# A change to a kernel

A Trainium2 kernel in Tile for eight cores. Each change is traced through the code before it is run; then its result is given, and at the end why.

## The inputs

From the reference program:

~~~python
kernel_name = 'mk_vit_tower_d1_tok_img256_r4_f80869'
~~~

The reference program's inputs, by name, type and shape, before any split over the cores:

~~~text
x: bfloat16 [16, 1, 224, 224]
L0_tok_W: bfloat16 [64, 64]
L0_tok_b: bfloat16 [64]
L0_attn_W_ih: bfloat16 [64, 64]
L0_attn_W_hh: bfloat16 [64, 64]
L0_attn_b_ih: bfloat16 [64]
L0_attn_b_hh: bfloat16 [64]
L0_ffn_gate_w: bfloat16 [64, 16]
L0_ffn_gate_b: bfloat16 [16]
L0_ffn_w1: bfloat16 [16, 64, 128]
L0_ffn_b1: bfloat16 [16, 128]
L0_ffn_w2: bfloat16 [16, 128, 64]
L0_ffn_b2: bfloat16 [16, 64]
L0_ffn_gamma: bfloat16 [64]
L0_ffn_beta: bfloat16 [64]
~~~

## The kernel

This version passes the check below.

~~~python
from contextlib import ExitStack
import ml_dtypes
import numpy as np
import concourse.bass as bass
from concourse import mybir
F32 = mybir.dt.float32
BF16 = mybir.dt.bfloat16
F16 = mybir.dt.float16
ACTF = mybir.ActivationFunctionType
ALU = mybir.AluOpType
PSUM = bass.MemoryType.PSUM
T, E = 16, 16
CH = [(0, 4), (4, 4), (8, 4), (12, 4)]
EPS = 1e-5
def input_shard_spec():
    return {"x": (None, None, ("core_a", "core_b"), "hbm")}
def _constants():
    q = np.zeros((64, 64), np.float64)
    for m in range(63):
        q[m, : m + 1] = 1.0
        q[m, m + 1] = -(m + 1)
        q[m] /= np.sqrt((m + 1) * (m + 2))
    qt = q.T
    c = np.zeros((128, 6, 128), np.float64)
    c[:64, 0, :64] = qt
    c[:64, 0, 64:] = qt
    c[64, 0, 63] = 1.0
    c[64, 0, 127] = 1.0
    c[:, 1, :] = np.eye(128)
    for j in range(2):
        s = slice(64 * j, 64 * j + 64)
        c[64 * j : 64 * j + 63, 2, j] = 1.0 / 64
        c[64 * j : 64 * j + 64, 2, 2 + j] = 1.0 / 64
        c[s, 3, s] = qt
        c[s, 4, s] = q
        c[s, 5, :64] = np.eye(64)
        c[s, 5, 64:] = np.eye(64)
    return c.reshape(128, 768).astype(np.float16)
def _selectors():
    c = np.zeros((68, 17, 128), np.float16)
    for j in range(2):
        for e in range(17):
            c[17 * j + e, e, 64 * j : 64 * j + 63] = 1.0
            c[34 + 17 * j + e, e, 64 * j + 63] = 1.0
    return c.reshape(68, 17 * 128)
def kernel(tc, ins, outs):
    with tc.manual_schedule():
        _body(tc, ins, outs)
def _body(tc, ins, outs):
    nc = tc.nc
    out = outs[0]
    PE, ACT, DVE, POOL, SP = nc.tensor, nc.scalar, nc.vector, nc.gpsimd, nc.sync
    cdram = nc.inline_tensor(_constants(), name="kconst")
    sdram = nc.inline_tensor(_selectors(), name="ksel")
    idram = nc.inline_tensor(np.eye(128).astype(ml_dtypes.bfloat16), name="kident")
    plan = []
    def at(t, fn, *a, **k):
        plan.append((t, len(plan), lambda: fn(*a, **k)))
    def run():
        for _, _, fn in sorted(plan, key=lambda p: p[:2]):
            fn()
    with ExitStack() as ctx:
        pool = ctx.enter_context(tc.tile_pool(name="sb", bufs=1))
        wk = ctx.enter_context(tc.tile_pool(name="wk", bufs=2))
        ps = ctx.enter_context(tc.tile_pool(name="ps", bufs=1, space=PSUM))
        dp = ctx.enter_context(tc.tile_pool(name="dp", bufs=1, space=bass.MemoryType.DRAM))
        def sb(shape, dt, name):
            return pool.tile(shape, dt, name=name)
        def bank(name, tag, shape=(128, 512), dt=F32):
            return ps.tile(list(shape), dt, name=name, tag=tag, bufs=4 if tag == "z" else 1)
        def mm(o, lhsT, rhs, start, stop):
            PE.matmul(o, lhsT=lhsT, rhs=rhs, start=start, stop=stop, skip_group_check=True)
        def mm1(o, lhsT, rhs):
            PE.matmul(o, lhsT=lhsT, rhs=rhs, start=True, stop=True)
        xin = sb([112, 8, 112], BF16, "xin")
        identb = sb([128, 128], BF16, "identb")
        cstA = sb([128, 3, 128], F16, "cstA")
        cstB = sb([128, 3, 128], F16, "cstB")
        sel = sb([68, 17, 128], F16, "sel")
        W = sb([64, 2, 64], BF16, "W")
        Wih = sb([64, 64], BF16, "Wih")
        Whh = sb([64, 2, 64], BF16, "Whh")
        bcol = sb([65, 1], BF16, "bcol")
        bhc = sb([128, 1], BF16, "bhc")
        boc = sb([128, 1], BF16, "boc")
        gamb = sb([128, 1], BF16, "gamb")
        w1r = sb([65, 16, 128], BF16, "w1r")
        gwr = sb([64, 16], BF16, "gwr")
        gbr = sb([98, 16], BF16, "gbr")
        w2r = sb([128, 16, 64], BF16, "w2r")
        b2r = sb([128, 2, 64], BF16, "b2r")
        def two(name):
            return ins[name][:, :].unsqueeze(1).broadcast_to([64, 2, 64])
        def col(name):
            return ins[name][:].unsqueeze(1)
        dum = sb([1, 2], F32, "dum")
        nhalf = sb([98, 4], F32, "nhalf")
        WqB = sb([128, 128], F16, "WqB")
        WTB = sb([128, 128], BF16, "WTB")
        WhhB = sb([128, 128], BF16, "WhhB")
        WihB = sb([128, 128], F16, "WihB")
        gqB = sb([128, 32], F16, "gqB")
        GG = [sb([98, 2, 128], F16, f"GG{k}") for k in range(2)]
        c3 = cdram[:, :].rearrange("p (s c) -> p s c", s=6)
        SP.dma_start(out=xin[:], in_=ins["x"][:, 0].rearrange("t (i p) w -> (t i) p w", p=8))
        ACT.dma_start(out=cstA[:], in_=c3[:, 0:3])
        DVE.memset(dum[:, 0:1], 0.0)
        ACT.activation(out=dum[:, 1:2], in_=dum[:, 0:1], func=ACTF.Tanh)
        SP.dma_start(out=W[:], in_=two("L0_tok_W"))
        for t_ in (WqB, WihB, WhhB, WTB, gqB, b2r):
            DVE.memset(t_[:], 0.0)
        DVE.memset(bcol[64:65, :], 1.0)
        POOL.dma_start(out=bcol[0:64, :], in_=col("L0_tok_b"))
        SP.dma_start(out=Wih[:], in_=ins["L0_attn_W_ih"][:, :])
        SP.dma_start(out=Whh[:], in_=two("L0_attn_W_hh"))
        POOL.dma_start(out=bhc[0:64, :], in_=col("L0_attn_b_ih"))
        POOL.dma_start(out=bhc[64:128, :], in_=col("L0_attn_b_hh"))
        SP.dma_start(out=cstB[:], in_=c3[:, 3:6])
        SP.dma_start(out=w2r[:], in_=ins["L0_ffn_w2"].rearrange("e f h -> f e h"))
        SP.dma_start(out=w1r[0:64], in_=ins["L0_ffn_w1"].rearrange("e h f -> h e f"))
        SP.dma_start(out=w1r[64:65], in_=ins["L0_ffn_b1"][:, :].unsqueeze(0))
        SP.dma_start(out=gwr[:], in_=ins["L0_ffn_gate_w"][:, :])
        SP.dma_start(out=gbr[:], in_=ins["L0_ffn_gate_b"][:].unsqueeze(0).broadcast_to([98, 16]))
        SP.dma_start(out=sel[:], in_=sdram[:, :].rearrange("p (s c) -> p s c", s=17))
        SP.dma_start(out=b2r[34:50, 0, :], in_=ins["L0_ffn_b2"][:, :])
        SP.dma_start(out=b2r[51:67, 1, :], in_=ins["L0_ffn_b2"][:, :])
        for j in (0, 64):
            SP.dma_start(out=gamb[j : j + 64, :], in_=col("L0_ffn_gamma"))
        SP.dma_start(out=boc[0:64, :], in_=col("L0_ffn_beta"))
        SP.dma_start(out=boc[64:128, :], in_=col("L0_tok_b"))
        SP.dma_start(out=identb[:], in_=idram[:, :])
        POOL.memset(nhalf[:], -0.5)
        for k in range(2):
            POOL.memset(GG[k][:], 0.0)
            POOL.memset(GG[k][:, :, 50:51], 1.0)
            POOL.memset(GG[k][:, :, 67:68], 1.0)
        C1, IDH = cstA[:, 0, :], cstA[:, 1, :]
        V12, V3 = cstA[:, 2, 0:2], cstA[:, 2, 2:4]
        QTB, QB, DUP = cstB[:, 0, :], cstB[:, 1, :], cstB[:, 2, :]
        Wd = W[:].rearrange("d a k -> d (a k)")
        Whd = Whh[:].rearrange("d a k -> d (a k)")
        def blk(dst, src, w=64, e1=DVE.tensor_copy, e2=DVE.tensor_copy):
            e1(out=dst[0:64, 0:w], in_=src[0:64])
            e2(out=dst[64:128, w : 2 * w], in_=src[64:128])
        xp = sb([112, 7, 2, 8, 8], BF16, "xp")
        xT = sb([128, T, 7, 7], BF16, "xT")
        ihT = sb([64, 64], BF16, "ihT")
        S = {}
        def xp_copy(a, cp):
            cp(
                out=xp[:, :, a],
                in_=xin[:].rearrange("n p (j a q) -> n j a p q", a=2, q=8)[:, :, a],
            )
        def wq():
            S["wq"] = bank("wq", "y0")
            mm1(S["wq"][:, 0:64], Wd, C1[0:64, 0:64])
            blk(WqB, S["wq"][:, 0:64])
        def transposes(h):
            j0, j1 = ((0, 4), (4, 7))[h]
            S["xt", h] = bank(f"xt{h}", "z", (128, 4, 112))
            for j in range(j0, j1):
                mm1(
                    S["xt", h][:, j - j0, :], xp[:, j].rearrange("n a p q -> n (a p q)"),
                    IDH[0:112, 0:112],
                )
        def xT_copy(h, t0, t1, cp):
            j0, j1 = ((0, 4), (4, 7))[h]
            src = S["xt", h][:, 0 : j1 - j0, 7 * t0 : 7 * t1]
            cp(
                out=xT[:, t0:t1, :, j0:j1].rearrange("k t i j -> k (t i) j"),
                in_=src.rearrange("k j n -> k n j"),
            )
        def wih_a():
            S["wi"] = bank("wi", "y1")
            mm1(S["wi"][0:64, 0:64], Wih[:], IDH[0:64, 0:64])
            ACT.copy(out=ihT[:], in_=S["wi"][0:64, 0:64])
        def wih_b():
            S["wh"] = bank("wh", "y0")
            mm1(S["wh"][:, 0:64], C1[0:64, :], ihT[:])
            mm1(S["wh"][:, 64:128], Whd, IDH[0:64, 0:64])
            blk(WihB, S["wh"][:, 0:64])
            blk(WhhB, S["wh"][:, 64:128])
        def xTs(t0, n):
            return xT[:, t0 : t0 + n].rearrange("k t i j -> k (t i j)")
        at(2.8, wq)
        at(2.81, xp_copy, 0, DVE.tensor_copy)
        at(2.82, xp_copy, 1, ACT.copy)
        at(3.2, transposes, 0)
        at(3.5, transposes, 1)
        at(3.6, xT_copy, 0, 0, 4, DVE.tensor_copy)
        at(3.7, xT_copy, 1, 0, 4, ACT.copy)
        at(4.2, xT_copy, 0, 4, 16, DVE.tensor_copy)
        at(4.3, xT_copy, 1, 4, 16, ACT.copy)
        at(4.5, wih_a)
        at(5.0, wih_b)
        def var_mm(sq, var_w, v_ps, n):
            for k in range(n):
                mm1(v_ps[:, 2 * k : 2 * k + 2], sq[:, 98 * k : 98 * k + 98], var_w)
        def eps_add(v_ps, n, name):
            vs = wk.tile([98, 2 * n], F32, name=f"vs{name}", tag=f"vs{n}")
            DVE.tensor_scalar(out=vs[:], in0=v_ps, scalar1=EPS, scalar2=None, op0=ALU.add)
            return vs
        def rsqrt(vs, n, name, dt):
            rs = wk.tile([98, 2 * n], dt, name=f"rs{name}", tag=f"rs{n}{dt}")
            POOL.tensor_tensor(out=rs[:], in0=vs[:], in1=nhalf[:, 0 : 2 * n], op=ALU.pow)
            return rs
        def spread(rs, b_ps, n):
            for k in range(n):
                for j in range(2):
                    mm1(
                        b_ps[64 * j : 64 * j + 64, 98 * k : 98 * k + 98],
                        rs[:, 2 * k + j : 2 * k + j + 1].broadcast_to([98, 64]), IDH[0:98, 0:98],
                    )
        u1 = [sb([128, 196], F16, f"u1_{g}") for g in range(4)]
        def bias_q(o, n):
            return (o, C1[0:65, :], bcol[:].broadcast_to([65, n]))
        def ln1(g, t):
            def h_mm():
                S["h", g] = bank(f"h{g}", "z", (128, 196))
                mm(*bias_q(S["h", g][:], 196), True, False)
                mm(S["h", g][:], WqB[:], xTs(4 * g, 4), False, True)
            def square():
                S["sq", g] = wk.tile([128, 196], BF16, name=f"sqa{g}", tag="sq")
                ACT.activation(out=S["sq", g][:], in_=S["h", g][:], func=ACTF.Square)
            def v1_copy():
                S["v1", g] = wk.tile([128, 196], F32, name=f"v1_{g}", tag=f"v1_{g}", bufs=1)
                DVE.tensor_copy(out=S["v1", g][:], in_=S["h", g][:])
            def var():
                S["vb", g] = bank(f"vb{g}", "m")
                var_mm(S["sq", g], V12, S["vb", g][0:98, 0:4], 2)
            def eps():
                S["vs", g] = eps_add(S["vb", g][0:98, 0:4], 2, f"a{g}")
            def pw():
                S["rs", g] = rsqrt(S["vs", g], 2, f"a{g}", F16)
            def spr():
                S["sp", g] = bank(f"sp{g}", "z", (128, 196))
                spread(S["rs", g], S["sp", g], 2)
            def mul():
                DVE.tensor_tensor(out=u1[g][:], in0=S["v1", g][:], in1=S["sp", g][:], op=ALU.mult)
            def x_part():
                if g % 2 == 0:
                    S["rnn", g // 2] = bank(f"rnn{g // 2}", "r", (128, 8, 49))
                    mm(
                        S["rnn", g // 2][:].rearrange("k t n -> k (t n)"), DUP,
                        bhc[:].broadcast_to([128, 392]), True, False,
                    )
                dst = S["rnn", g // 2][:, 4 * (g % 2) : 4 * (g % 2) + 4].rearrange("k t n -> k (t n)")
                mm(dst, WihB[:], u1[g][:], False, False)
            at(t, h_mm)
            at(t + 0.35, square)
            at(t + 0.4, v1_copy)
            at(t + 0.7, var)
            at(t + 0.95, eps)
            at(t + 1.15, pw)
            at(t + 2.3, spr)
            at(t + 2.65, mul)
            return x_part
        T_LN = 4.1
        T_R = 7.3
        SR = 0.52
        xpart = [ln1(g, T_LN + 1.05 * g) for g in range(4)]
        for g in range(4):
            at(max(T_LN + 1.05 * g + 3.05, T_R + 8 * SR * (g // 2) - 0.25), xpart[g])
        R = [sb([128, n, 49], F16, f"R{c}") for c, (t0, n) in enumerate(CH)]
        where = [(c, t - t0) for c, (t0, n) in enumerate(CH) for t in range(t0, t0 + n)]
        def rnn_step(t):
            dst = S["rnn", t // 8][:, t % 8, :]
            if t:
                c, tl = where[t - 1]
                mm(dst, WhhB[:], R[c][:, tl, :], False, True)
            c, tl = where[t]
            ACT.activation(out=R[c][:, tl, :], in_=dst, func=ACTF.Tanh)
        for t in range(T):
            at(T_R + SR * t, rnn_step, t)
        w1q = sb([128, 16, 128], F16, "w1q")
        gbf = sb([98, 4, 16], F32, "gbf")
        w2c = sb([128, 16, 64], BF16, "w2c")
        b2c = sb([128, 2, 64], F32, "b2c")
        b2h = sb([128, 128], F16, "b2h")
        gamf = sb([128, 1], F32, "gamf")
        def w1_prep(k):
            p_ = bank(f"w1p{k}", "z")
            mm1(p_[:], C1[0:65, :], w1r[:, 4 * k : 4 * k + 4, :].rearrange("h e f -> h (e f)"))
            DVE.tensor_scalar(
                out=w1q[:, 4 * k : 4 * k + 4, :].rearrange("h e f -> h (e f)"), in0=p_[:],
                scalar1=0.5, scalar2=None, op0=ALU.mult,
            )
        def gq_prep():
            p_ = bank("gqp", "y1")
            mm1(p_[:, 0:16], C1[0:64, :], gwr[:])
            blk(gqB, p_[:, 0:16], 16)
            POOL.tensor_copy(out=gbf[:], in_=gbr[:].unsqueeze(1).broadcast_to([98, 4, 16]))
        def center(dst, src, n, name):
            s_ = sb([128, n], F32, f"cs{name}")
            DVE.reduce_sum(out=s_[:], in_=src, axis=mybir.AxisListType.X)
            POOL.tensor_scalar(out=s_[:], in0=s_[:], scalar1=1.0 / 64, scalar2=None, op0=ALU.mult)
            POOL.tensor_tensor(
                out=dst, in0=src, in1=s_[:].unsqueeze(2).broadcast_to([128, n, 64]), op=ALU.subtract
            )
        def w2_prep():
            center(w2c[:], w2r[:], 16, "w2")
        def b2_prep():
            center(b2c[:], b2r[:], 2, "b2")
            POOL.tensor_scalar(
                out=b2h[:], in0=b2c[:].rearrange("k a h -> k (a h)"), scalar1=0.5, scalar2=None,
                op0=ALU.mult,
            )
            POOL.tensor_copy(out=gamf[:], in_=gamb[:])
        def wt_prep():
            p_ = bank("wtp", "y0")
            mm1(p_[:, 0:64], Wd, IDH[0:64, 0:64])
            blk(WTB, p_[:, 0:64])
        at(T_R + 0.3, gq_prep)
        for k in range(4):
            at(T_R + 0.5 + 0.7 * k, w1_prep, k)
        at(T_R + 3.4, w2_prep)
        at(T_R + 6.0, b2_prep)
        at(T_R + 5.0, wt_prep)
        v16 = [sb([128, 49 * n], F16, f"v16_{c}") for c, (t0, n) in enumerate(CH)]
        gT = [sb([128, 49 * n], F16, f"gT{c}") for c, (t0, n) in enumerate(CH)]
        gB, gdr = {}, {}
        for c, (t0, n) in enumerate(CH):
            if c:
                gB[c] = sb([128, 17, 49 * n], F16, f"gB{c}")
                gdr[c] = dp.tile([68, 49 * n], F16, name=f"gdr{c}")
        def gate(c, t):
            t0, n = CH[c]
            cw, nk = 49 * n, n // 2
            G = 2 * nk
            L = {}
            gg = GG[c % 2]
            sc = gg[:, 0:nk, 0:34].rearrange("n k (a e) -> n k a e", a=2)
            gp = gg[:, 0:nk, 34:68].rearrange("n k (a e) -> n k a e", a=2)
            def q_mm():
                L["q"] = bank(f"q{c}", "y1" if c == 1 else "m")
                L["qp"], L["vp"] = L["q"][:, 0:cw], L["q"][0:98, 200 : 200 + G]
                mm(*bias_q(L["qp"], cw), True, False)
                mm(L["qp"], WqB[:], xTs(t0, n), False, False)
                mm(L["qp"], QTB, R[c][:].rearrange("k t n -> k (t n)"), False, True)
            def v_copy():
                DVE.tensor_copy(out=v16[c][:], in_=L["qp"])
            def square():
                L["sq"] = wk.tile([128, cw], BF16, name=f"sqb{c}", tag="sqb")
                DVE.tensor_tensor(out=L["sq"][:], in0=v16[c][:], in1=v16[c][:], op=ALU.mult)
            def var():
                for k in range(nk):
                    mm1(
                        L["q"][0:98, 256 + 32 * k : 288 + 32 * k], v16[c][:, 98 * k : 98 * k + 98],
                        gqB[:],
                    )
                var_mm(L["sq"], V12, L["vp"], nk)
            def eps():
                L["vs"] = eps_add(L["vp"], nk, f"b{c}")
            def pw():
                L["rs"] = rsqrt(L["vs"], nk, f"b{c}", F32)
                L["rs4"] = L["rs"][:].rearrange("n (k a) -> n k a", k=nk)
            def rs_col():
                POOL.tensor_copy(out=sc[:, :, :, 16], in_=L["rs4"])
            def scale():
                L["lr"] = wk.tile([98, G, 16], F32, name=f"lr{c}", tag="lr")
                DVE.tensor_tensor(
                    out=L["lr"][:],
                    in0=L["q"][0:98, 256 : 256 + 16 * G].rearrange("n (g e) -> n g e", g=G),
                    in1=L["rs"][:].unsqueeze(2).broadcast_to([98, G, 16]), op=ALU.mult,
                )
            def bias():
                L["lg"] = wk.tile([98, G, 16], F32, name=f"lg{c}", tag="lg")
                DVE.tensor_tensor(out=L["lg"][:], in0=L["lr"][:], in1=gbf[:, 0:G], op=ALU.add)
            def top():
                L["mx"] = wk.tile([98, G, 8], F32, name=f"mx{c}", tag="mx")
                for k in range(G):
                    DVE.max(out=L["mx"][:, k, :], in_=L["lg"][:, k, :])
            def mean():
                L["sm"] = wk.tile([98, G], F32, name=f"sm{c}", tag="sm")
                DVE.tensor_tensor(
                    out=L["sm"][:], in0=L["mx"][:, :, 0], in1=L["mx"][:, :, 1], op=ALU.add
                )
            def mask():
                L["mk"] = wk.tile([98, G, 16], F32, name=f"mk{c}", tag="mk")
                DVE.tensor_tensor(
                    out=L["mk"][:], in0=L["lg"][:],
                    in1=L["mx"][:, :, 1:2].broadcast_to([98, G, 16]), op=ALU.is_ge,
                )
            def diff():
                L["dl"] = wk.tile([98, G, 16], F32, name=f"dl{c}", tag="dl")
                DVE.scalar_tensor_tensor(
                    out=L["dl"][:], in0=L["sm"][:].unsqueeze(2).broadcast_to([98, G, 16]),
                    scalar=-0.5, in1=L["lg"][:], op0=ALU.mult, op1=ALU.add,
                )
            def tanh():
                L["th"] = wk.tile([98, G, 16], F32, name=f"th{c}", tag="th")
                ACT.activation(out=L["th"][:], in_=L["dl"][:], func=ACTF.Tanh)
            def plain():
                for a in range(2):
                    DVE.scalar_tensor_tensor(
                        out=gp[:, :, a, 0:16],
                        in0=L["th"][:].rearrange("n (k a) e -> n k a e", a=2)[:, :, a, :],
                        scalar=1.0, in1=L["mk"][:].rearrange("n (k a) e -> n k a e", a=2)[:, :, a, :],
                        op0=ALU.add, op1=ALU.mult,
                    )
            def scaled():
                DVE.tensor_tensor(
                    out=sc[:, :, :, 0:16], in0=gp[:, :, :, 0:16],
                    in1=L["rs4"].unsqueeze(3).broadcast_to([98, nk, 2, 16]), op=ALU.mult,
                )
            def trans():
                L["t"] = bank(f"t{c}", "m", (128, cw))
                for k in range(nk):
                    mm1(L["t"][:, 98 * k : 98 * k + 98], gg[:, k, :], IDH[0:98, 0:98])
            def g_copy():
                ACT.copy(out=gT[c][:], in_=L["t"][:])
            def put():
                SP.dma_start(out=gdr[c][:], in_=gT[c][0:68, :])
            def get(j):
                for r0, r1, d0, d1 in ((17 * j, 17 * j + 17, 0, 63), (34 + 17 * j, 51 + 17 * j, 63, 64)):
                    SP.dma_start(
                        out=gB[c][64 * j + d0 : 64 * j + d1].rearrange("p e n -> p (e n)"),
                        in_=gdr[c][r0:r1, :].rearrange("e n -> (e n)").unsqueeze(0)
                        .broadcast_to([d1 - d0, 17 * cw]),
                    )
            for dt, fn in (
                (0.27, q_mm), (0.65, v_copy), (1.0, square), (1.25, var), (1.45, eps), (1.65, pw),
                (2.8, rs_col), (2.75, scale), (3.0, bias), (3.2, top), (3.6, mean), (3.7, mask),
                (3.85, diff), (4.05, tanh), (4.35, plain), (4.65, scaled), (4.9, trans), (5.25, g_copy),
            ):
                at(t + dt, fn)
            if c:
                at(t + 5.6, put)
                at(t + 7.6, get, 0)
                at(t + 7.65, get, 1)
        def moe(c, t, P, tx):
            t0, n = CH[c]
            cw = 49 * n
            ge = 392 // cw
            NG = 16 // ge
            L = {}
            def xs_alloc():
                L["xs"] = wk.tile([128, 17, cw], F16, name=f"xs{c}", tag=f"xs{n}")
            def xs_psum(e0, ne):
                b_ = bank(f"gb{c}_{e0}", "z", (128, ge, cw))
                for e in range(ne):
                    mm1(b_[:, e], sel[:, e0 + e, :], gT[c][0:68, :])
                DVE.tensor_tensor(
                    out=L["xs"][:, e0 : e0 + ne, :],
                    in0=v16[c][:].unsqueeze(1).broadcast_to([128, ne, cw]), in1=b_[:, 0:ne], op=ALU.mult,
                )
            def xs_sbuf(e0, ne):
                DVE.tensor_tensor(
                    out=L["xs"][:, e0 : e0 + ne, :],
                    in0=v16[c][:].unsqueeze(1).broadcast_to([128, ne, cw]),
                    in1=gB[c][:, e0 : e0 + ne, :], op=ALU.mult,
                )
            def first(p):
                if p == 0:
                    L["y"] = [bank(f"y{c}_{r}", f"y{r}", (128, cw)) for r in range(2)]
                L["z", p] = [bank(f"z{c}_{p}_{j}", "z", (128, ge, cw)) for j in range(2)]
                for el in range(ge):
                    e = ge * p + el
                    for j in range(2):
                        for f in range(2):
                            mm(
                                L["z", p][j][64 * f : 64 * f + 64, el],
                                w1q[64 * j : 64 * j + 64, e, 64 * f : 64 * f + 64],
                                L["xs"][64 * j : 64 * j + 64, e, :], True, True,
                            )
            def evac(p, j):
                h_ = wk.tile([128, ge * cw], BF16, name=f"h{c}_{p}_{j}", tag="h", bufs=8)
                L["h", p, j] = h_
                hd = h_[:].rearrange("f (e n) -> f e n", e=ge)
                if j == 1 and p % 2 == 1:
                    DVE.tensor_relu(out=hd, in_=L["z", p][j][:])
                else:
                    ACT.activation(out=hd, in_=L["z", p][j][:], func=ACTF.Relu)
            def second(p):
                for el in range(ge):
                    e = ge * p + el
                    for j in range(2):
                        for r in range(2):
                            mm(
                                L["y"][r][64 * j : 64 * j + 64, :],
                                w2c[64 * r : 64 * r + 64, e, :],
                                L["h", p, j][64 * r : 64 * r + 64, el * cw : (el + 1) * cw],
                                e == 0, e == 15 and r == 1,
                            )
            def rest():
                mm(L["y"][0][:], b2h[:], gT[c][:], False, False)
                mm(L["y"][0][:], QB, L["xs"][:, 16, :], False, True)
            if c == 0:
                at(tx, xs_alloc)
                for p in range(NG):
                    at(tx + max(0, p - 1) * P, xs_psum, ge * p, ge)
                at(tx + NG * P, xs_psum, 16, 1)
            else:
                at(tx, xs_alloc)
                for p in range(NG):
                    ne = ge if p < NG - 1 else ge + 1
                    at(tx + (p + 0.5) * P, xs_sbuf, ge * p, ne)
            for p in range(NG):
                at(t + p * P, first, p)
                at(t + p * P + 0.4, evac, p, 0)
                at(t + p * P + 0.41, evac, p, 1)
                at(t + (p + 2) * P + 0.05, second, p)
            at(t + (NG + 1) * P + 0.1, rest)
            return L
        mine = [sb([98, n // 2, 128], BF16, f"mine{c}") for c, (t0, n) in enumerate(CH)]
        recv = [[sb([14, 8, 896], BF16, f"recv{c}_{k}") for k in range(n // 2)] for c, (t0, n) in enumerate(CH)]
        def finish(c, t, M, cc):
            t0, n = CH[c]
            cw, nk = 49 * n, n // 2
            L = {}
            def res():
                L["b"] = bank(f"ob{c}", "r")
                L["hr"], L["vp"] = L["b"][:, 256 : 256 + cw], L["b"][0:98, 200 : 200 + 2 * nk]
                mm(L["hr"], DUP, boc[:].broadcast_to([128, cw]), True, False)
                mm(L["hr"], WTB[:], xTs(t0, n), False, False)
                mm(L["hr"], IDH, R[c][:].rearrange("k t n -> k (t n)"), False, True)
            def half():
                L["y1"] = wk.tile([128, cw], F32, name=f"y1_{c}", tag="y1")
                ACT.copy(out=L["y1"][:], in_=M["y"][1][:])
            def total():
                L["yy"] = wk.tile([128, cw], F32, name=f"yy{c}", tag="yy")
                DVE.tensor_tensor(out=L["yy"][:], in0=L["y1"][:], in1=M["y"][0][:], op=ALU.add)
            def square():
                L["sq"] = wk.tile([128, cw], BF16, name=f"sqc{c}", tag="sqc")
                ACT.activation(out=L["sq"][:], in_=L["yy"][:], func=ACTF.Square)
            def var():
                var_mm(L["sq"], V3, L["vp"], nk)
            def eps():
                L["vs"] = eps_add(L["vp"], nk, f"c{c}")
            def pw():
                L["rs"] = rsqrt(L["vs"], nk, f"c{c}", F16)
            def spr():
                spread(L["rs"], L["b"][:, 0:cw], nk)
            def norm():
                L["t1"] = wk.tile([128, cw], F32, name=f"t1{c}", tag="t1")
                DVE.scalar_tensor_tensor(
                    out=L["t1"][:], in0=L["yy"][:], scalar=gamf[:, 0:1], in1=L["b"][:, 0:cw],
                    op0=ALU.mult, op1=ALU.mult,
                )
            def add():
                L["o"] = wk.tile([128, cw], BF16, name=f"o{c}", tag="o")
                DVE.tensor_tensor(out=L["o"][:], in0=L["t1"][:], in1=L["hr"], op=ALU.add)
            def trans():
                L["op"] = bank(f"op{c}", "r", (98, nk, 128), BF16)
                for k in range(nk):
                    PE.transpose(L["op"][:, k, :], L["o"][:, 98 * k : 98 * k + 98], identb[:])
            def m_copy():
                ACT.copy(out=mine[c][:], in_=L["op"][:])
            def send():
                L["inc"] = 0
                for k in range(nk):
                    L["inc"] += cc.remote_dma_broadcast_einops(
                        recv[c][k][:], mine[c][:, k, :], remote_sem=cc.sems[c],
                        repeat="R (p j) f -> S p R (j f)", sizes={"j": 7},
                    )
            def store():
                cc.wait_inc(cc.sems[c], L["inc"], acquire=[r[:] for r in recv[c]])
                for k in range(nk):
                    for tl in range(2):
                        (SP, ACT)[tl].dma_start(
                            out=out[t0 + 2 * k + tl].rearrange("(a i b j) d -> i a (b j d)", a=4, i=7, b=2),
                            in_=recv[c][k][7 * tl : 7 * tl + 7].rearrange("i (a b) f -> i a (b f)", a=4),
                        )
            for dt, fn in (
                (-0.5, res), (0.0, half), (0.35, total), (0.75, square), (1.1, var), (1.35, eps),
                (1.5, pw), (2.6, spr), (2.95, norm), (3.3, add), (3.6, trans), (3.95, m_copy),
                (4.3, send), (6.5, store),
            ):
                at(t + dt, fn)
        with tc.collective(
            replica_groups=[list(range(8))], shared_outs=[r[:] for rc in recv for r in rc], sems=len(CH)
        ) as cc:
            P = 0.72
            tm = 0
            for c, (t0, n) in enumerate(CH):
                tg = max(T_R + SR * (t0 + n - 1), (0, 0, 16.4, 21.8)[c])
                gate(c, tg)
                ready = tg + 6.3 if c == 0 else tg + 11.2
                tm = max(ready, tm)
                NG = 16 // (392 // (49 * n))
                M = moe(c, tm, P, tm - 0.9 if c == 0 else max(tm - NG * P * 0.75, tg + 10.5))
                finish(c, tm + (NG + 2.3) * P, M, cc)
                tm += NG * P
            run()
~~~

## The check

Each version is built for the chip and then run in the instruction-level simulator with its race detector on. The run must end, and the outputs must be finite and agree with the reference within bounds. A version can fail by a data race, a semaphore race, a deadlock, NaN or inf, wrong values, a read of memory that it has not written, or a refusal by the build. The simulator fills memory that was never written with NaN and refuses most reads of bytes that still belong to an earlier tile. Tile gives a tile its slot at its first write; tiles of one tag take their slots in the order in which the code first writes them, while other ready work may be reordered; a deadlock over slots is found when the kernel is built.

## Change 1, to the kernel above

~~~diff
--- before.py
+++ after.py
@@ -115,10 +115,10 @@
         SP.dma_start(out=Whh[:], in_=two("L0_attn_W_hh"))
         POOL.dma_start(out=bhc[0:64, :], in_=col("L0_attn_b_ih"))
         POOL.dma_start(out=bhc[64:128, :], in_=col("L0_attn_b_hh"))
+        SP.dma_start(out=w1r[0:64], in_=ins["L0_ffn_w1"].rearrange("e h f -> h e f"))
+        SP.dma_start(out=w1r[64:65], in_=ins["L0_ffn_b1"][:, :].unsqueeze(0))
         SP.dma_start(out=cstB[:], in_=c3[:, 3:6])
         SP.dma_start(out=w2r[:], in_=ins["L0_ffn_w2"].rearrange("e f h -> f e h"))
-        SP.dma_start(out=w1r[0:64], in_=ins["L0_ffn_w1"].rearrange("e h f -> h e f"))
-        SP.dma_start(out=w1r[64:65], in_=ins["L0_ffn_b1"][:, :].unsqueeze(0))
         SP.dma_start(out=gwr[:], in_=ins["L0_ffn_gate_w"][:, :])
         SP.dma_start(out=gbr[:], in_=ins["L0_ffn_gate_b"][:].unsqueeze(0).broadcast_to([98, 16]))
         SP.dma_start(out=sel[:], in_=sdram[:, :].rearrange("p (s c) -> p s c", s=17))
@@ -175,24 +175,24 @@
             mm1(S["wi"][0:64, 0:64], Wih[:], IDH[0:64, 0:64])
             ACT.copy(out=ihT[:], in_=S["wi"][0:64, 0:64])
         def wih_b():
-            S["wh"] = bank("wh", "y0")
+            S["wh"] = bank("wh", "y1")
             mm1(S["wh"][:, 0:64], C1[0:64, :], ihT[:])
             mm1(S["wh"][:, 64:128], Whd, IDH[0:64, 0:64])
             blk(WihB, S["wh"][:, 0:64])
             blk(WhhB, S["wh"][:, 64:128])
         def xTs(t0, n):
             return xT[:, t0 : t0 + n].rearrange("k t i j -> k (t i j)")
-        at(2.8, wq)
         at(2.81, xp_copy, 0, DVE.tensor_copy)
-        at(2.82, xp_copy, 1, ACT.copy)
-        at(3.2, transposes, 0)
-        at(3.5, transposes, 1)
-        at(3.6, xT_copy, 0, 0, 4, DVE.tensor_copy)
-        at(3.7, xT_copy, 1, 0, 4, ACT.copy)
-        at(4.2, xT_copy, 0, 4, 16, DVE.tensor_copy)
+        at(2.82, xp_copy, 1, DVE.tensor_copy)
+        at(2.9, wq)
+        at(3.3, transposes, 0)
+        at(3.6, transposes, 1)
+        at(3.9, xT_copy, 0, 0, 4, DVE.tensor_copy)
+        at(4.1, xT_copy, 1, 0, 4, ACT.copy)
+        at(4.15, xT_copy, 0, 4, 16, DVE.tensor_copy)
         at(4.3, xT_copy, 1, 4, 16, ACT.copy)
-        at(4.5, wih_a)
-        at(5.0, wih_b)
+        at(4.35, wih_a)
+        at(5.5, wih_b)
         def var_mm(sq, var_w, v_ps, n):
             for k in range(n):
                 mm1(v_ps[:, 2 * k : 2 * k + 2], sq[:, 98 * k : 98 * k + 98], var_w)
@@ -214,7 +214,7 @@
         u1 = [sb([128, 196], F16, f"u1_{g}") for g in range(4)]
         def bias_q(o, n):
             return (o, C1[0:65, :], bcol[:].broadcast_to([65, n]))
-        def ln1(g, t):
+        def ln1(g):
             def h_mm():
                 S["h", g] = bank(f"h{g}", "z", (128, 196))
                 mm(*bias_q(S["h", g][:], 196), True, False)
@@ -239,28 +239,26 @@
                 DVE.tensor_tensor(out=u1[g][:], in0=S["v1", g][:], in1=S["sp", g][:], op=ALU.mult)
             def x_part():
                 if g % 2 == 0:
-                    S["rnn", g // 2] = bank(f"rnn{g // 2}", "r", (128, 8, 49))
+                    S["rnn", g // 2] = bank(f"rnn{g // 2}", ("r", "y0")[g // 2], (128, 8, 49))
                     mm(
                         S["rnn", g // 2][:].rearrange("k t n -> k (t n)"), DUP,
                         bhc[:].broadcast_to([128, 392]), True, False,
                     )
                 dst = S["rnn", g // 2][:, 4 * (g % 2) : 4 * (g % 2) + 4].rearrange("k t n -> k (t n)")
                 mm(dst, WihB[:], u1[g][:], False, False)
-            at(t, h_mm)
-            at(t + 0.35, square)
-            at(t + 0.4, v1_copy)
-            at(t + 0.7, var)
-            at(t + 0.95, eps)
-            at(t + 1.15, pw)
-            at(t + 2.3, spr)
-            at(t + 2.65, mul)
-            return x_part
-        T_LN = 4.1
-        T_R = 7.3
-        SR = 0.52
-        xpart = [ln1(g, T_LN + 1.05 * g) for g in range(4)]
+            at((4.43, 4.65, 5.6, 5.75)[g], h_mm)
+            at((4.78, 5.0, 5.95, 6.3)[g], square)
+            at((5.03, 6.05, 7.5, 7.85)[g], v1_copy)
+            at((5.13, 5.3, 6.3, 6.65)[g], var)
+            at((5.42, 5.6, 6.6, 7.55)[g], eps)
+            at((5.62, 6.61, 7.6, 8.6)[g], pw)
+            at((6.75, 7.72, 8.75, 9.75)[g], spr)
+            at((7.2, 8.2, 9.2, 10.2)[g], mul)
+            at((7.6, 8.6, 9.6, 10.6)[g], x_part)
+        T_R = 7.95
+        SR = 0.5
         for g in range(4):
-            at(max(T_LN + 1.05 * g + 3.05, T_R + 8 * SR * (g // 2) - 0.25), xpart[g])
+            ln1(g)
         R = [sb([128, n, 49], F16, f"R{c}") for c, (t0, n) in enumerate(CH)]
         where = [(c, t - t0) for c, (t0, n) in enumerate(CH) for t in range(t0, t0 + n)]
         def rnn_step(t):
@@ -281,10 +279,11 @@
         def w1_prep(k):
             p_ = bank(f"w1p{k}", "z")
             mm1(p_[:], C1[0:65, :], w1r[:, 4 * k : 4 * k + 4, :].rearrange("h e f -> h (e f)"))
-            DVE.tensor_scalar(
-                out=w1q[:, 4 * k : 4 * k + 4, :].rearrange("h e f -> h (e f)"), in0=p_[:],
-                scalar1=0.5, scalar2=None, op0=ALU.mult,
-            )
+            w1d = w1q[:, 4 * k : 4 * k + 4, :].rearrange("h e f -> h (e f)")
+            if k % 2:
+                DVE.tensor_scalar(out=w1d, in0=p_[:], scalar1=0.5, scalar2=None, op0=ALU.mult)
+            else:
+                ACT.mul(out=w1d, in_=p_[:], mul=0.5)
         def gq_prep():
             p_ = bank("gqp", "y1")
             mm1(p_[:, 0:16], C1[0:64, :], gwr[:])
@@ -307,15 +306,15 @@
             )
             POOL.tensor_copy(out=gamf[:], in_=gamb[:])
         def wt_prep():
-            p_ = bank("wtp", "y0")
+            p_ = bank("wtp", "z")
             mm1(p_[:, 0:64], Wd, IDH[0:64, 0:64])
             blk(WTB, p_[:, 0:64])
-        at(T_R + 0.3, gq_prep)
         for k in range(4):
-            at(T_R + 0.5 + 0.7 * k, w1_prep, k)
-        at(T_R + 3.4, w2_prep)
-        at(T_R + 6.0, b2_prep)
-        at(T_R + 5.0, wt_prep)
+            at((5.95, 6.4, 7.1, 8.1)[k], w1_prep, k)
+        at(8.7, gq_prep)
+        at(11.05, w2_prep)
+        at(13.65, b2_prep)
+        at(14.55, wt_prep)
         v16 = [sb([128, 49 * n], F16, f"v16_{c}") for c, (t0, n) in enumerate(CH)]
         gT = [sb([128, 49 * n], F16, f"gT{c}") for c, (t0, n) in enumerate(CH)]
         gB, gdr = {}, {}
@@ -328,6 +327,7 @@
             cw, nk = 49 * n, n // 2
             G = 2 * nk
             L = {}
+            EW = DVE if c < 2 else POOL
             gg = GG[c % 2]
             sc = gg[:, 0:nk, 0:34].rearrange("n k (a e) -> n k a e", a=2)
             gp = gg[:, 0:nk, 34:68].rearrange("n k (a e) -> n k a e", a=2)
@@ -341,7 +341,7 @@
                 DVE.tensor_copy(out=v16[c][:], in_=L["qp"])
             def square():
                 L["sq"] = wk.tile([128, cw], BF16, name=f"sqb{c}", tag="sqb")
-                DVE.tensor_tensor(out=L["sq"][:], in0=v16[c][:], in1=v16[c][:], op=ALU.mult)
+                EW.tensor_tensor(out=L["sq"][:], in0=v16[c][:], in1=v16[c][:], op=ALU.mult)
             def var():
                 for k in range(nk):
                     mm1(
@@ -365,14 +365,14 @@
                 )
             def bias():
                 L["lg"] = wk.tile([98, G, 16], F32, name=f"lg{c}", tag="lg")
-                DVE.tensor_tensor(out=L["lg"][:], in0=L["lr"][:], in1=gbf[:, 0:G], op=ALU.add)
+                EW.tensor_tensor(out=L["lg"][:], in0=L["lr"][:], in1=gbf[:, 0:G], op=ALU.add)
             def top():
                 L["mx"] = wk.tile([98, G, 8], F32, name=f"mx{c}", tag="mx")
                 for k in range(G):
                     DVE.max(out=L["mx"][:, k, :], in_=L["lg"][:, k, :])
             def mean():
                 L["sm"] = wk.tile([98, G], F32, name=f"sm{c}", tag="sm")
-                DVE.tensor_tensor(
+                EW.tensor_tensor(
                     out=L["sm"][:], in0=L["mx"][:, :, 0], in1=L["mx"][:, :, 1], op=ALU.add
                 )
             def mask():
@@ -399,12 +399,12 @@
                         op0=ALU.add, op1=ALU.mult,
                     )
             def scaled():
-                DVE.tensor_tensor(
+                EW.tensor_tensor(
                     out=sc[:, :, :, 0:16], in0=gp[:, :, :, 0:16],
                     in1=L["rs4"].unsqueeze(3).broadcast_to([98, nk, 2, 16]), op=ALU.mult,
                 )
             def trans():
-                L["t"] = bank(f"t{c}", "m", (128, cw))
+                L["t"] = bank(f"t{c}", "r" if c in (1, 2) else "m", (128, cw))
                 for k in range(nk):
                     mm1(L["t"][:, 98 * k : 98 * k + 98], gg[:, k, :], IDH[0:98, 0:98])
             def g_copy():
@@ -418,16 +418,17 @@
                         in_=gdr[c][r0:r1, :].rearrange("e n -> (e n)").unsqueeze(0)
                         .broadcast_to([d1 - d0, 17 * cw]),
                     )
+            slow = 1.0 if c < 2 else 1.35
             for dt, fn in (
-                (0.27, q_mm), (0.65, v_copy), (1.0, square), (1.25, var), (1.45, eps), (1.65, pw),
-                (2.8, rs_col), (2.75, scale), (3.0, bias), (3.2, top), (3.6, mean), (3.7, mask),
-                (3.85, diff), (4.05, tanh), (4.35, plain), (4.65, scaled), (4.9, trans), (5.25, g_copy),
+                (0.23, q_mm), (0.58, v_copy), (0.95, square), (1.28, var), (1.55, eps), (1.75, pw),
+                (2.84, rs_col), (2.83, scale), (3.08, bias), (3.35, top), (3.83, mean), (3.9, mask),
+                (4.04, diff), (4.3, tanh), (4.58, plain), (4.92, scaled), (5.18, trans), (5.52, g_copy),
             ):
-                at(t + dt, fn)
+                at(t + dt * slow, fn)
             if c:
-                at(t + 5.6, put)
-                at(t + 7.6, get, 0)
-                at(t + 7.65, get, 1)
+                at(t + 5.9 * slow, put)
+                at(t + 5.9 * slow + 2.0, get, 0)
+                at(t + 5.9 * slow + 2.05, get, 1)
         def moe(c, t, P, tx):
             t0, n = CH[c]
             cw = 49 * n
@@ -467,7 +468,7 @@
                 h_ = wk.tile([128, ge * cw], BF16, name=f"h{c}_{p}_{j}", tag="h", bufs=8)
                 L["h", p, j] = h_
                 hd = h_[:].rearrange("f (e n) -> f e n", e=ge)
-                if j == 1 and p % 2 == 1:
+                if c and j == 1 and p % 2 == 1:
                     DVE.tensor_relu(out=hd, in_=L["z", p][j][:])
                 else:
                     ACT.activation(out=hd, in_=L["z", p][j][:], func=ACTF.Relu)
@@ -557,28 +558,29 @@
                 cc.wait_inc(cc.sems[c], L["inc"], acquire=[r[:] for r in recv[c]])
                 for k in range(nk):
                     for tl in range(2):
-                        (SP, ACT)[tl].dma_start(
+                        (SP, ACT if t0 + n == T else SP)[tl].dma_start(
                             out=out[t0 + 2 * k + tl].rearrange("(a i b j) d -> i a (b j d)", a=4, i=7, b=2),
                             in_=recv[c][k][7 * tl : 7 * tl + 7].rearrange("i (a b) f -> i a (b f)", a=4),
                         )
+            slow = 1.0 if t0 + n == T else 1.35
             for dt, fn in (
-                (-0.5, res), (0.0, half), (0.35, total), (0.75, square), (1.1, var), (1.35, eps),
-                (1.5, pw), (2.6, spr), (2.95, norm), (3.3, add), (3.6, trans), (3.95, m_copy),
-                (4.3, send), (6.5, store),
+                (-0.5, res), (0.0, half), (0.36, total), (0.78, square), (1.2, var), (1.45, eps),
+                (1.65, pw), (2.75, spr), (3.15, norm), (3.6, add), (4.05, trans), (4.4, m_copy),
+                (4.8, send), (7.2, store),
             ):
-                at(t + dt, fn)
+                at(t + dt * slow, fn)
         with tc.collective(
             replica_groups=[list(range(8))], shared_outs=[r[:] for rc in recv for r in rc], sems=len(CH)
         ) as cc:
-            P = 0.72
-            tm = 0
+            tm = T_R + 3 * SR + 6.9
             for c, (t0, n) in enumerate(CH):
-                tg = max(T_R + SR * (t0 + n - 1), (0, 0, 16.4, 21.8)[c])
+                P = 0.86 if c == 0 else 0.75
+                tg = (T_R + 3 * SR, T_R + 7 * SR + 0.6, 16.8, 21.8)[c]
                 gate(c, tg)
-                ready = tg + 6.3 if c == 0 else tg + 11.2
-                tm = max(ready, tm)
+                if c:
+                    tm = max(tg + (11.2 if c == 1 else 13.5), tm)
                 NG = 16 // (392 // (49 * n))
-                M = moe(c, tm, P, tm - 0.9 if c == 0 else max(tm - NG * P * 0.75, tg + 10.5))
+                M = moe(c, tm, P, tm - 0.9 if c == 0 else max(tm - NG * P * 0.75, tm - 0.7 if c == 1 else 0))
                 finish(c, tm + (NG + 2.3) * P, M, cc)
                 tm += NG * P
             run()
~~~

### Trace

1. Hunks in order.
- The `w1r` loads move ahead of `cstB` and `w2r` on SP.
- `wh` moves from PSUM tag `y0` to `y1`. Times of `wq`, the transposes and `xT_copy` change, and the second `xp_copy` goes to DVE.
- `ln1` gets explicit time tables; `rnn1` moves from `r` to `y0`; `T_R=7.95`, `SR=0.5`.
- `w1_prep` alternates ACT and DVE; `wtp` moves from `y0` to `z`; prep times are fixed numbers.
- `gate`: `EW` is POOL for c of 2 and 3; `t1` and `t2` move to tag `r`; `slow` is 1.35 for c of 2 and 3.
- `moe`: all evacuations of c=0 go to ACT.
- `finish`: `slow` is 1.35 except for the last chunk; store queues change.
- The chunk loop: P is 0.86 then 0.75; new `tg`, `tm`, and a new `tx` expression.

2. How order arises. `run()` sorts `plan` by time and emits the closures, so a plan time is an emission order, not a delay. A reader emitted before its only writer gets no dependence on that writer. Every time below is compared as emission order.

3. Moved loads. `w1r` rows 0..64 are loaded on SP before `run()`; `w1_prep(0)` reads at 5.95 inside it. `cstB` (DUP, QTB) is also loaded before `run()`. Both closed by the load lines standing above it.

4. Tag `y0` (one slot). `wq` at 2.9 is written and read in one closure. `rnn1` is first written by `x_part` g=2 at 9.6; `rnn_step(15)` is at 7.95+7.5 = 15.45. Chunk 0 first writes `y0_0` in `second(0)` at 16.35+1.72+0.05 = 18.12. Disjoint.
Tag `y1`: `wi` 4.35, `wh` 5.5, `gqp` 8.7, then `q1` from 12.28 to its last read in `scale` at 14.88, then `y0_1` at 18.12. Disjoint.

5. Tag `m`. `vb0` is written at 5.13, `vb1` at 5.3, yet `eps` of g=0 is at 5.42. Does PE block for ever? `eps` of g=0 is on DVE and needs only `var` of g=0; the DVE work before it (`v1_copy` at 5.03, the xT copies) needs PE work before 5.13. PE waits briefly and goes on. Later: `vb2` 6.3 follows `eps` 5.6; `vb3` 6.65 follows 6.6; `q0` 9.68..12.28; `t0` 14.63..14.97; `q2` 17.11..20.62; `q3` 22.11..25.62; `t3` 28.79. Closed.

6. Tag `z` (four slots). At 5.95 the holders are `h1` (until 6.05), `h2`, `h3` and `w1p0`: four. At 7.1 they are `h2`, `h3`, `sp0` and `w1p2`: four. `wtp` at 14.55 is written and read in one closure. Fits.

7. Recurrence. `mul` times 7.2, 8.2, 9.2, 10.2 precede `x_part` 7.6, 8.6, 9.6, 10.6. Step 0 is at 7.95, step 4 at 9.95 (after 8.6), step 8 at 11.95, step 12 at 13.95. The DUP matmul with `start` opens each bank once before the parts. WihB and WhhB are written at 5.5. Closed.

8. New operands. `EW` on POOL touches `v16`, `sq`, `lr`, `lg`, `gbf`, `mx`, `sm`, `gg` and `rs`, all SBUF, so the rule in the Trainium skill's PSUM page that GpSimd cannot touch PSUM is respected. `ACT.mul` reads an fp32 PSUM bank and writes F16 SBUF, which that page permits. Closed.

9. Chunk times.
- c=0: tg 9.45, tm 16.35, P 0.86, NG = 16//(392//196) = 8; `finish` at 16.35+8.858 = 25.208; tm becomes 23.23.
- c=1: tg 12.05, tm = max(23.25, 23.23) = 23.25, P 0.75; `finish` at 30.975; tm becomes 29.25.
- c=2: tg 16.8, tm = max(30.3, 29.25) = 30.3; `finish` at 38.025; tm becomes 36.3.
- c=3: tg 21.8, tm = max(35.3, 36.3) = 36.3; `finish` at 44.025.

10. Does `xs_sbuf` still follow the `get` that fills `gB[c]`? The writer is `at(t + 5.9 * slow + 2.0, get, 0)` and its twin at +2.05. The reader is `at(tx + (p + 0.5) * P, xs_sbuf, ge * p, ne)`, whose operand is `in1=gB[c][:, e0 : e0 + ne, :]`. The old `tx` had the floor `tg + 10.5`; the new floor is `tm - 0.7 if c == 1 else 0`.
- c=1: gets at 19.95 and 20.0; tx = max(18.75, 22.55) = 22.55, first read 22.925. Safe.
- c=2: `slow` is 1.35, so `put` is at 24.765 and the gets at 16.8+7.965+2.0 = 26.765 and 26.815. tx = max(30.3-4.5, 0) = 25.8, so `xs_sbuf(0)` is at 25.8+0.375 = 26.175. That is before both gets. p=1, at 26.925, is after them.
- c=3: gets at 31.765 and 31.815; tx = 31.8, first read 32.175. Safe.

11. Could other bytes stand in `gB[2]` at 26.175? It is its own `sb` tile named `gB2` in a pool with `bufs=1`, and the only writes to it are the two DMAs in each of `get(0)` and `get(1)`. No memset touches it. The read of experts 0 and 1 for chunk 2 is therefore of a tile with no earlier write, and by the slot rule with no slot yet.

12. Tag `r`. `rnn0` lasts from 7.6 to 11.45, `t1` 17.23..17.57, `t2` 23.79..24.25, `ob0` from 24.533 to `add` at 30.07. Then `op0` is first written by `trans` at 25.208+5.4675 = 30.68, but `res` of c=1 writes `ob1` at 30.975-0.675 = 30.30. So `ob1` takes the slot ahead of `op0`. `ob1` is free only after `add` of c=1 at 35.84, which needs `spr` of c=1 on PE at 34.69, behind the `op0` transposes. If PE keeps the emitted order this is a cycle; if ready PE work may pass the blocked transposes, it resolves, provided ready ACT and Pool work may likewise pass `m_copy` and `send` of c=0, which wait for those transposes. For c=2 `res` is 37.35 after `op1` at 36.44 and `m_copy` 36.92; for c=3 `res` 43.525 follows `op2` at 43.49. A second, later fault is thus possible.

13. Other tags. `xs4` (two slots): xs2 is first written at 26.175 after `rest` of c=0 at 24.19; xs3 at 32.175 after `rest` of c=1 at 30.1. Store queues only move DMAs from ACT to SP for the first three chunks, after the same `wait_inc`. Closed.

14. Weighing. The read of `gB2` at 26.175 before its only writers at 26.765 is fixed by the sorted plan and holds on every schedule. The `r` slot cycle comes later in emission, at 30.30 to 30.68, and depends on whether the emitted order is kept. The main alternative is that the build reports that slot cycle without having objected to the unwritten read. The forecast is a failure by a read of memory never written, met first in chunk 2's first `xs_sbuf`.

Verdict before the run: it reads memory that it has not written, or goes out of bounds (chance of passing: 3 in 100).

### Result

The version deadlocked.

~~~text
concourse.bass_interp.DeadlockException: Deadlock detected!
Tile op0_1020 (needed by I-1021, InstMatmult from kernel.py::547) is waiting for a slot of tag 'r' of pool 'ps' (bufs=1); all of that tag's slots are held by ob1_1003.
If the tiles on a line above must be live at the same time, raise bufs= for their tag or give some of them another tag.
Core 0, ins I-1022, InstMatmult from kernel.py::547 deadlocked waiting for instruction I-1021, InstMatmult from kernel.py::547 to start in instruction I-1022
Core 0, ins I-1031, InstMatmult from kernel.py::72 deadlocked waiting for instruction I-1022, InstMatmult from kernel.py::547 to start in instruction I-1031
Core 0, ins I-1032, InstMatmult from kernel.py::72 deadlocked waiting for instruction I-1031, InstMatmult from kernel.py::72 to start in instruction I-1032
Core 0, ins I-1033, InstMatmult from kernel.py::72 deadlocked waiting for instruction I-1031, InstMatmult from kernel.py::72 to start in instruction I-1033
Core 0, ins I-1035, InstMatmult from kernel.py::72 deadlocked waiting for instruction I-1031, InstMatmult from concourse/kerne
~~~

## Trying a fix

Step 12 found it: `op0_1020` waits for tag `r`, held by `ob1_1003`, whose release lies behind those transposes on PE. Moving `op` to tag `m`, idle after `t3`, separates their lives. Step 10's early `gB2` read also needs its `tx` floor back.

~~~diff
--- before.py
+++ after.py
@@ -543,5 +543,5 @@
                 DVE.tensor_tensor(out=L["o"][:], in0=L["t1"][:], in1=L["hr"], op=ALU.add)
             def trans():
-                L["op"] = bank(f"op{c}", "r", (98, nk, 128), BF16)
+                L["op"] = bank(f"op{c}", "m", (98, nk, 128), BF16)
                 for k in range(nk):
                     PE.transpose(L["op"][:, k, :], L["o"][:, 98 * k : 98 * k + 98], identb[:])
@@ -581,5 +581,5 @@
                     tm = max(tg + (11.2 if c == 1 else 13.5), tm)
                 NG = 16 // (392 // (49 * n))
-                M = moe(c, tm, P, tm - 0.9 if c == 0 else max(tm - NG * P * 0.75, tm - 0.7 if c == 1 else 0))
+                M = moe(c, tm, P, tm - 0.9 if c == 0 else max(tm - NG * P * 0.75, tm - 0.7 if c == 1 else tg + 10.5))
                 finish(c, tm + (NG + 2.3) * P, M, cc)
                 tm += NG * P
~~~

The last `g_copy` from `m` is at 29.25 and `op0` comes at 30.68, so no new bank is needed. Each `ob` follows the preceding chunk's `add`. Chunk 2 now reads `gB2` from 27.675, after the gets at 26.765 and 26.815. The `y0` slot is still requested before `total` at two chunk joins, but that `total` needs no later PE work. A further hidden fault remains the main risk. Chance of passing: 87 in 100.

The patched version passed the check.

The run confirms the two edits together; neither was tested alone, and the patched version was not run on a chip. For the check they cure both faults, with no new bank. `tx` for chunks 2 and 3 goes back to `tg + 10.5`, so the change's earlier multiplies there are given up, although chunk 3's first read, at 32.175, already followed its gets. Another place to mend the slot cycle, not tried here, would be the `finish` times.

## Why change 1 failed

The rule comes from the check's text: a tile gets its slot at its first write, and a deadlock over slots is found at build. Before the change spacing protected `r`: `m_copy` of c=0 stood at 26.53, ahead of `res` of c=1 at 29.06. For the unwritten `gB2`, the rule is that a reader emitted before its only writer gets no dependence on it. The floor `tg + 10.5` had kept it after gets ending at `tg + 7.65`.

On a chip. The build stops while the instructions are being ordered, so no program exists and nothing reaches a chip.

The trace in hindsight. Step 12 found the cycle but left it open: "if ready PE work may pass the blocked transposes, it resolves". The printed `with tc.manual_schedule():` and the sorted calls in `run()` pointed to a kept PE order, although no printed text states what that call does and the check's text lets other ready work be reordered. The message shows PE instructions waiting for preceding ones to start, so nothing passed.

Step 14 ranked by emission time and put the read of `gB2` first. The check's text says that a slot deadlock is found when the kernel is built, whereas no printed rule places the unwritten read in the build. The arithmetic of step 10 holds: the read is a second fault, which the first run did not report. In the patched version `tx` for c=2 is 27.3 and the first read is at 27.675, after both gets.

To carry over. When a change stretches or shifts a per-chunk timetable under manual scheduling, compare the first writes of each tag whose slots may all be held across neighbouring chunks, and check that the slot awaited can come free without work queued on the engine behind the waiting tile. A slot cycle ends the build, so rank it ahead of faults that only a run would meet.
